# A change to a kernel

A Trainium2 kernel in raw Bass. Each change is traced through the code before it is run; then its result is given, and at the end why.

## The inputs

From the reference program:

~~~python
kernel_name = 'mk_decoder_preln_d1_seqx_r4_f80cf7'
~~~

The reference program's inputs, by name, type and shape:

~~~text
x: float32 [4, 512, 256]
ctx_1024: float32 [4, 512, 256]
L0_attn_w_qkv: float32 [256, 3072]
L0_attn_w_out: float32 [1024, 256]
L0_ffn_w_router: float32 [256, 8]
L0_ffn_w1: float32 [8, 256, 512]
L0_ffn_w3: float32 [8, 256, 512]
L0_ffn_w2: float32 [8, 512, 256]
L0_ffn_sw1: float32 [256, 512]
L0_ffn_sw3: float32 [256, 512]
L0_ffn_sw2: float32 [512, 256]
~~~

## The kernel

This version passes the check below. Parts that the changes do not touch are left out, as marked.

~~~python
from contextlib import ExitStack
import concourse.bass as bass
import concourse.mybir as mybir
from concourse.alu_op_type import AluOpType as ALU
# ... lines 5 to 10 stand in the diff
B, S, D = 4, 512, 256
T = B * S
NT = T // P
QT = S // P
DC = D // P
H = 16
DH = 64
HP = H * DH // P
W = 64
KW = W + P
XD = D // H
XS = 6 * XD
HG = 4
NG = H // HG
# ... lines 25 to 30 stand in the diff
def decoder_layer(nc, x, ctx, w_qkv, w_out, w_router, w1, w3, w2, sw1, sw3, sw2, out):
    with ExitStack() as es:
        def sb(name, shape, dt=F32):
            return es.enter_context(nc.sbuf_tensor(name, shape, dt))
        def sem(name):
            return es.enter_context(nc.semaphore(name))
        ps = es.enter_context(nc.psum_tensor("ps", [P, 8, 512], F32))
# ... lines 38 to 44 stand in the diff
        rstd = sb("rstd", [P, NT])
# ... lines 46 to 92 stand in the diff
        c_loaded = sem("c_loaded")
        stats_ready, mv_ready, var_ready, std_ready = sem("stats_ready"), sem("mv_ready"), sem("var_ready"), sem("std_ready")
        rstd_ready, xn_ready = sem("rstd_ready"), sem("xn_ready")
        turned, xnT_ready = sem("turned"), sem("xnT_ready")
        zeroed, consts_ready = sem("zeroed"), sem("consts_ready")
        hi_ready, rest1_ready, mid_ready, parts_ready = sem("hi_ready"), sem("rest1_ready"), sem("mid_ready"), sem("parts_ready")
        parts_stored = [sem("parts_stored0"), sem("parts_stored1")]
        wqkv_loaded, wo_loaded = sem("wqkv_loaded"), sem("wo_loaded")
        q_filled, k_filled, v_filled = sem("q_filled"), sem("k_filled"), sem("v_filled")
        q_ready, k_ready, v_ready = sem("q_ready"), sem("k_ready"), sem("v_ready")
        scores_filled, max_ready, exp_done = sem("scores_filled"), sem("max_ready"), sem("exp_done")
        rinv_ready, probs_ready = sem("rinv_ready"), sem("probs_ready")
        prT_filled, prT_ready = sem("prT_filled"), sem("prT_ready")
        oT_filled, oT_ready, y_filled = sem("oT_filled"), sem("oT_ready"), sem("y_filled")
        x1_ready = sem("x1_ready")
        split_loaded = [sem(f"split_loaded{g}") for g in range(NG)]
        vp_ready = sem("vp_ready")
        xs_filled = sem("xs_filled")
        nmax_ready, part1_ready, m2_ready = sem("nmax_ready"), sem("part1_ready"), sem("m2_ready")
        m2T_filled, m2T_ready, m_loaded = sem("m2T_filled"), sem("m2T_ready"), sem("m_loaded")
# ... lines 113 to 129 stand in the diff
                for s, v in x_waits(t):
                    dve.wait_ge(s, v)
                nc.vector.bn_stats(stats[:, t, :], xs[:, t, :]).then_inc(stats_ready, 1)
            dve.wait_ge(stats_ready, NT * (n + 1))
            for t in range(NT):
                nc.vector.bn_aggr(mv[:, t, :], stats[:, t, :]).then_inc(mv_ready, 1)
            dve.wait_ge(mv_ready, NT * (n + 1))
            nc.vector.tensor_scalar(rstd[:, :], mv[:, :, 1], EPS, None, ALU.add).then_inc(var_ready, 1)
# ... lines 138 to 140 left out
            for t in range(NT):
# ... lines 142 to 146 left out
        def turn(pe, src, b, c, bank, done):
            for t in range(QT):
                mm = nc.tensor.transpose(ps[:, bank, t * P:(t + 1) * P], src[:, QT * b + t, c * P:(c + 1) * P], ident[:])
# ... lines 150 to 156 left out
        bank_of = {use: RING[n % 3] for n, use in enumerate(order)}
        def bank_left(use, hp, last):
            at = order.index(use)
            if last and order[at - 3][0] in "qkv" and order[at - 3][1] == 0:
                at -= 3
            if at < 3:
                return [(x1_ready, 1 + 2 * B * hp), (v_ready, B * hp + 1)]
            name, b, i = order[at - 3]
# ... lines 165 to 170 stand in the diff
            for b in range(B):
                sp.dma_start(xs[:, QT * b:QT * (b + 1), :], x_in[b]).then_inc(x_loaded[b], 16)
            for c in range(DC):
                sp.dma_start(wqkv[:, c, :, :], wqkv_in[c, :, :, 0, :]).then_inc(wqkv_loaded, 16)
            sp.dma_start(wo[:, :], wo_in[0]).then_inc(wo_loaded, 16)
            sp.dma_start(cs[:, :, :], c_in).then_inc(c_loaded, 16)
            def store_parts(scr, n0):
                for n in range(B * DC):
                    b, c = n // DC, n % DC
# ... lines 180 to 185 stand in the diff
                for c in range(DC):
                    sp.dma_start(wqkv[:, c, :, :], wqkv_in[c, :, :, hp + 1, :]).then_inc(wqkv_loaded, 16)
                sp.wait_ge(y_filled, hp * 2 * B + 2 * B)
                sp.dma_start(wo[:, :], wo_in[hp + 1]).then_inc(wo_loaded, 16)
            store_parts(scr_q, B * DC)
            for i in range(2):
                sp.wait_ge(parts_stored[i], 16 * 3 * B * DC)
            def load_split(b, g):
                hs = slice(HG * g, HG * (g + 1))
                ts = bass.ds(b * S, S)
                for rows, parts, scr, dst in ((0, (0, 1, 2), scr_q, qp), (3 * XD, (0, 1), scr_q, qp), (5 * XD, (0,), scr_q, qp)):
                    n = XD * len(parts)
                    src = scr.rearrange("h i d t -> (i d) h t")[0:n, hs, ts]
                    sp.dma_start(dst[rows:rows + n, hs, :], src).then_inc(split_loaded[g], 16)
                for seg, i in enumerate((0, 0, 0, 1, 1, 2)):
                    src = scr_k[hs, i, :, ts].rearrange("h d t -> d h t")
                    sp.dma_start(kp[XD * seg:XD * (seg + 1), hs, :], src).then_inc(split_loaded[g], 16)
            def load_max(n, g):
# ... lines 204 to 209 stand in the diff
            with sp.Fori(0, B - 1) as b:
                for g in range(NG):
                    n = b * NG + g
# ... lines 213 to 239 stand in the diff
                           allow_small_or_imprecise_dtypes=True).then_inc(consts_ready, 1)
            nc.gpsimd.memset(qa[:], 0.0).then_inc(consts_ready, 1)
            nc.gpsimd.memset(qb[:], 0.0).then_inc(consts_ready, 1)
# ... lines 243 to 249 stand in the diff
            nc.gpsimd.affine_select(out=ident[:], in_=ident[:], compare_op=ALU.not_equal, fill=1.0, base=0,
                                    pattern=[[-1, P]], channel_multiplier=1).then_inc(zeroed, 1)
# ... lines 252 to 264 stand in the diff
                    pool.wait_ge(rinv_ready, n + 1)
                    for t in range(QT):
                        cur = pr[:, b % 2, t, :, W:]
                        inv = rinv[:, b % 2, 2 * t:2 * t + 2].unsqueeze(2).to_broadcast([P, 2, KW])
                        nc.gpsimd.tensor_tensor(cur, cur, inv, ALU.mult).then_inc(probs_ready, 1)
            pool.wait_ge(c_loaded, 16)
            def values(b):
                src = cs[:, bass.ds(b * QT, QT), :].rearrange("p t (h d) -> p t h d", h=H)
                for t in range(QT):
                    nc.gpsimd.tensor_copy(vp[:, t, :, 0:XD], src[:, t]).then_inc(vp_ready, 1)
            values(0)
# ... lines 276 to 281 stand in the diff
            for n in range(B * DC):
                b, c = n // DC, n % DC
                act.wait_ge(turned, n + 1)
                nc.scalar.activation(xnT[:, c, b * S:(b + 1) * S], ps[:, n, :], ACT.Copy).then_inc(xnT_ready, 1)
            def split_scalar(n0, turned0, scale):
                for n in range(B * DC):
                    act.wait_ge(turned, turned0 + n + 1)
                    if n0 + n >= 2:
                        act.wait_ge(parts_stored[n % 2], 48 * ((n0 + n) // 2))
                    nc.scalar.activation(part[:, n % 2, 0, :], ps[:, n, :], ACT.Copy, scale=scale).then_inc(hi_ready, 1)
                    act.wait_ge(rest1_ready, n0 + n + 1)
                    nc.scalar.activation(part[:, n % 2, 1, :], rest[:, n % 2, :], ACT.Copy).then_inc(mid_ready, 1)
# ... lines 294 to 302 left out
            def copy_q(n, b):
                act.wait_ge(q_filled, n + 1)
                bank = bank_of["q", b, 0]
# ... lines 306 to 332 left out
            def cross_group(n, more):
                for u in range(16):
# ... lines 335 to 338 left out
                    nc.scalar.activation(ex[:, kt_ % 2, h, :], ps[:, 4 + u % 2, :], ACT.Exp).then_inc(ex_ready, 1)
                    if u == 7 and more:
                        copy_mT(n + 1)
                act.wait_ge(pv_done, 4 * n + 4)
                nc.scalar.activation(xoT[:, :], ps[:, 6, :], ACT.Copy).then_inc(xoT_ready, 1)
            with act.Fori(0, B - 1) as b:
                for g in range(NG):
                    cross_group(b * NG + g, True)
            for g in range(NG):
                cross_group((B - 1) * NG + g, g < NG - 1)
            ln_scalar(act, 2)
            for n in range(B * DC):
                b, c = n // DC, n % DC
# ... lines 352 to 370 stand in the diff
            def split_vector(n0, scale):
                for n in range(B * DC):
                    dve.wait_ge(hi_ready, n0 + n + 1)
                    nc.vector.scalar_tensor_tensor(rest[:, n % 2, :], ps[:, n, :], scale, part[:, n % 2, 0, :],
                                                   ALU.mult, ALU.subtract).then_inc(rest1_ready, 1)
                    dve.wait_ge(mid_ready, n0 + n + 1)
                    nc.vector.tensor_tensor(part[:, n % 2, 2, :], rest[:, n % 2, :], part[:, n % 2, 1, :],
                                            ALU.subtract).then_inc(parts_ready, 1)
            split_vector(0, 1.0)
            def copy_kv(n, b):
                for filled, ready, name in ((k_filled, k_ready, "k"), (v_filled, v_ready, "v")):
                    dve.wait_ge(filled, n + 1)
                    dst = kt[:, b % 2, W:] if name == "k" else vv[:, b % 2, :, :].rearrange("p t n -> p (t n)")
# ... lines 384 to 392 left out
            def copy_prT(n, b):
                for t in range(QT):
                    src = ps[:, bank_of["pT", b, t], :].rearrange("p (h k q) -> p h k q", h=2, k=2)
# ... lines 396 to 453 left out
            def cross_group(n, b, g, more):
                if more:
# ... lines 456 to 458 left out
            with dve.Fori(0, B - 1) as b:
                for g in range(NG):
                    cross_group(b * NG + g, b, g, True)
            for g in range(NG):
                cross_group((B - 1) * NG + g, B - 1, g, g < NG - 2)
            ln_vector(dve, 2, lambda t: [(x2_ready, B * NG)] if t == 0 else [])
            steps = [0]
            def then(op):
# ... lines 467 to 524 stand in the diff
                turn(pe, xn, b, c, n, turned)
            pe.wait_ge(c_loaded, 16)
            for n in range(B * DC):
                pe.wait_ge(xnT_ready, n + 1)
                turn(pe, cs, n // DC, n % DC, n, turned)
            def await_bank(use, hp, last):
                for s, v in bank_left(use, hp, last):
                    pe.wait_ge(s, v)
                return ps[:, bank_of[use], :]
            def project(b, hp, last, first=False):
# ... lines 535 to 537 left out
                for s, filled in ((0, q_filled), (1, k_filled), (2, v_filled)):
                    use = ("qkv"[s], b, 0)
                    o = ps[:, bank_of[use], :] if first else await_bank(use, hp, last)
                    if s < 2:
                        for c in range(DC):
                            mm = nc.tensor.matmul(o, wqkv[:, c, s, :], xnT[:, c, b * S:(b + 1) * S], start=(c == 0), stop=(c == DC - 1))
                    else:
                        for t in range(QT):
                            for c in range(DC):
                                k0 = b * S + t * P
                                mm = nc.tensor.matmul(o[:, t * P:(t + 1) * P], xnT[:, c, k0:k0 + P], wqkv[:, c, 2, :],
                                                      start=(c == 0), stop=(c == DC - 1))
                    mm.then_inc(filled, 1)
            def scores(n, b):
                pe.wait_ge(q_ready, 2 * n + 2)
                pe.wait_ge(k_ready, n + 1)
                for t in range(QT):
                    if b >= 1:
                        pe.wait_ge(exp_done, 2 * QT * (n - 1) + 2 * t + 2)
                    for h in range(2):
# ... lines 558 to 560 left out
                        mm = nc.tensor.matmul(o, q, kt[:, b % 2, t * P:t * P + KW], start=False, stop=True)
                    mm.then_inc(scores_filled, 1)
            def attend(n, b, hp, last):
                for t in range(QT):
                    use = ("pT", b, t)
                    pe.wait_ge(probs_ready, QT * n + t + 1)
                    bank = await_bank(use, hp, last)
                    for h in range(2):
                        for k in ((1,) if t == 0 else (0, 1)):
                            o = bank[:, (2 * h + k) * P:(2 * h + k + 1) * P]
                            mm = nc.tensor.transpose(o, pr[:, b % 2, t, h, k * P:(k + 1) * P], ident[:])
# ... lines 572 to 574 left out
                for t in range(QT):
                    w = KW if t < QT - 1 else P
                    for h in range(2):
                        mm = nc.tensor.matmul(ps[h * DH:(h + 1) * DH, 6, t * P:t * P + w], vv[:, b % 2, t, h * DH:(h + 1) * DH],
                                              prT[:, h, t, 0:w], start=(t == 0), stop=(t == QT - 1), skip_group_check=True)
                mm.then_inc(oT_filled, 1)
            def project_out(n, b, hp, last):
                pe.wait_ge(oT_ready, n + 1)
                pe.wait_ge(wo_loaded, 16 * hp + 16)
                for i in range(2):
                    bank = await_bank(("y", b, i), hp, last)
                    for j in range(2):
                        t = 2 * i + j
                        mm = nc.tensor.matmul(bank[:, j * D:(j + 1) * D], oT[:, t * P:(t + 1) * P], wo[:, :],
# ... lines 589 to 610 left out
            def cross_scores(n, g, u):
# ... lines 612 to 615 left out
                for j in range(2):
                    mm = nc.tensor.matmul(ps[:, 2 * (u % 2) + j, :], qp[0:XS, hh, (2 * q2 + j) * P:(2 * q2 + j + 1) * P],
                                          kp[0:XS, hh, :], start=True, stop=True)
                mm.then_inc(xs_filled, 1)
            def turn_max(n, par, left=0):
                pe.wait_ge(m2_ready, n + 1)
                if left:
                    pe.wait_ge(x2_ready, left)
                for t in range(QT):
                    o = ps[0:2 * HG, 7, t * P // 2:(t + 1) * P // 2].bitcast(BF16)
                    src = xm2[:, par, :, :, t].rearrange("p i h -> p (i h)")
                    mm = nc.tensor.transpose(o, src, ident_b[:])
                mm.then_inc(m2T_filled, 1)
            def cross_exp_scores(n, g, u):
# ... lines 630 to 636 stand in the diff
                pe.wait_ge(ex_ready, 16 * n + 4 * k + 4)
                for h in range(HG):
                    mm = nc.tensor.matmul(ps[32 * h:32 * h + 32, 6, :], vp[:, k, HG * g + h, :], ex[:, k % 2, h, :],
                                          start=(k == 0), stop=(k == QT - 1), skip_group_check=True)
                mm.then_inc(pv_done, 1)
            pe.wait_ge(parts_ready, 2 * B * DC)
            for n in range(2):
# ... lines 644 to 647 left out
            def cross_group(n, b, g, more, more_max):
# ... lines 649 to 667 left out
                for t in range(QT):
                    mm = nc.tensor.transpose(ps[:, 7, t * P:(t + 1) * P], xoT[:, t * P:(t + 1) * P], ident[:])
                mm.then_inc(xoN_filled, 1)
            with pe.Fori(0, B - 1) as b:
                for g in range(NG):
                    cross_group(b * NG + g, b, g, True, True)
            for g in range(NG):
                cross_group((B - 1) * NG + g, B - 1, g, g < NG - 2, g < NG - 1)
            for n in range(B * DC):
                b, c = n // DC, n % DC
                pe.wait_ge(xn_ready, 2 * NT + QT * (b + 1))
                turn(pe, xn, b, c, n, turned)
            pe.wait_ge(wr_loaded, 16)
# ... lines 681 to 724 stand in the diff
def kernel(**inputs):
    import numpy as _np
    import concourse.bacc as _bacc
    from concourse import mybir as _mybir
    from concourse.bass_utils import run_bass_kernel_spmd as _run
    nc = _bacc.Bacc("TRN2", target_bir_lowering=False, num_devices=1)
    arrays, args = {}, []
    for name in _INS:
        a = _np.ascontiguousarray(inputs[name])
        arrays[f"in_{name}_dram"] = a
        args.append(nc.dram_tensor(f"in_{name}_dram", a.shape, _mybir.dt.from_np(a.dtype), kind="ExternalInput").ap())
    for i, (shape, dtype) in enumerate(_OUTS):
# ... lines 737 to 741 left out
~~~

## The check

Each version is built for the chip and then run in the instruction-level simulator with its race detector on. The run must end, and the outputs must be finite and agree with the reference within bounds. A version can fail by a data race, a semaphore race, a deadlock, NaN or inf, wrong values, a read of memory that it has not written, or a refusal by the build. The simulator fills memory that was never written with NaN and refuses most reads of bytes that still belong to an earlier tile.

## Change 1, to the kernel above

~~~diff
--- before.py
+++ after.py
@@ -5,6 +5,7 @@
 F32 = mybir.dt.float32
 BF16 = mybir.dt.bfloat16
 U32 = mybir.dt.uint32
+I32 = mybir.dt.int32
 ACT = mybir.ActivationFunctionType
 AXX = mybir.AxisListType.X
 P = 128
@@ -25,6 +26,11 @@
 NE = 8
 F = 512
 FC = F // P
+TOP = 2
+MT = (TOP * T + NE * (P - 1)) // P
+assert MT % 2 == 1
+SLOTS = MT * P
+SHARED_FIRST = 2
 EPS = 1e-5
 MASKED = -3.0e38
 RING = (4, 5, 7)
@@ -38,7 +44,6 @@
         xs = sb("xs", [P, NT, D])
         xn = sb("xn", [P, NT, D])
         xnT = sb("xnT", [P, DC, T])
-        cs = sb("cs", [P, NT, D])
         stats = sb("stats", [P, NT, 6])
         mv = sb("mv", [P, NT, 2])
         std = sb("std", [P, NT])
@@ -46,47 +51,94 @@
         ident = sb("ident", [P, P])
         ident_b = sb("ident_b", [P, P], BF16)
         mask = sb("mask", [P, 2, KW], BF16)
-        wqkv = sb("wqkv", [P, DC, 3, P])
-        wo = sb("wo", [P, D])
-        qa = sb("qa", [P, 2, S])
-        qb = sb("qb", [P, 2, S])
-        kt = sb("kt", [P, 2, W + S])
-        vv = sb("vv", [P, 2, QT, P])
-        pr = sb("pr", [P, 2, QT, 2, 2 * P])
-        prT = sb("prT", [P, 2, QT, KW])
-        oT = sb("oT", [P, S])
+        WREG = NE * DC * F
+        region_a = sb("region_a", [P, 2 * WREG])
+        region_b = sb("region_b", [P, 19200])
+        def planner(region):
+            at = [0]
+            def view(*shape, dt=F32):
+                n = 1
+                for k in shape:
+                    n *= k
+                words = n if dt is F32 else n // 2
+                ap = region[:, at[0]:at[0] + words]
+                at[0] += words
+                assert at[0] <= region.shape[1], (at[0], region.shape)
+                ap = ap if dt is F32 else ap.bitcast(dt)
+                names = "abcd"[:len(shape)]
+                return ap.rearrange(f"p ({' '.join(names)}) -> p {' '.join(names)}", **dict(zip(names[1:], shape[1:])))
+            return view
+        view = planner(region_a)
+        wqkv = view(DC, 3, P)
+        wo = view(D)
+        qa = view(2, S)
+        qb = view(2, S)
+        kt = view(2, W + S)
+        vv = view(2, QT, P)
+        pr = region_a[:, 8192:8192 + 4096].rearrange("p (i t h k) -> p i t h k", i=2, t=QT, h=2)
+        prT = view(2, QT, KW)
+        oT = view(S)
         nmax = sb("nmax", [P, 2, 2 * QT])
         rsum = sb("rsum", [P, 2, 2 * QT])
         rinv = sb("rinv", [P, 2, 2 * QT])
-        part = sb("part", [P, 2, 3, S], BF16)
-        rest = sb("rest", [P, 2, S])
-        qp = sb("qp", [XS + 2, H, S], BF16)
-        kp = sb("kp", [XS + 2, H, S], BF16)
-        vp = sb("vp", [P, QT, H, 32])
-        ex = sb("ex", [P, 2, HG, S])
+        view = planner(region_b)
+        cs = view(NT, D)
+        qp = view(H, S, dt=BF16)
+        kp = view(H, S, dt=BF16)
+        vp = view(QT, H, 32)
+        view_split = planner(region_b)
+        view_split(3 * NT * D + 2048)
+        part = view_split(2, 3, S, dt=BF16)
+        rest = view_split(2, S)
+        ex = view(2, HG, S)
+        xoT = view(S)
         xnm = sb("xnm", [P, 2, HG, QT])
         xm2 = sb("xm2", [P, 2, 2, HG, QT], BF16)
         xmT = sb("xmT", [2 * HG, S], BF16)
-        xoT = sb("xoT", [P, S])
         xr = sb("xr", [P, QT, HG])
         xo = sb("xo", [P, QT, HG, XD])
+        view = planner(region_a)
+        w1s = view(NE, DC * F)
+        w3s = view(NE, DC * F)
+        view = planner(region_b)
+        w2s = view(NE, FC * D)
+        wa = view(DC, F)
+        wb = view(DC, F)
+        wc = view(FC, D)
+        gt = view(2, S)
+        ht = view(2, FC, S)
+        xg, xgT = xn[:, 0:2, :], xn[:, 2:4, :].rearrange("p i (c t) -> p i c t", c=DC)
+        yrow, yg = xn[:, 4:6, :], xn[:, 6:10, :]
+        gs = gt
+        hid = ht[:, 0, 0:2, :]
+        hidT = ht[:, 0, 2:4, :].rearrange("p i (m t) -> p i m t", m=FC)
         wr = sb("wr", [P, DC, NE])
-        wa = sb("wa", [P, 2, DC, F])
-        wb = sb("wb", [P, 2, DC, F])
-        wc = cs[:, 0:2 * FC, :].rearrange("p (e c) d -> p e c d", e=2)
-        gt = prT[:, :, :, :].rearrange("p h t k -> p (h t k)")[:, 0:2 * S].rearrange("p (i s) -> p i s", i=2)
-        ht = pr[:, :, :, :, :].rearrange("p a b c d -> p (a b c d)").rearrange("p (i m s) -> p i m s", i=2, m=FC)
+        lmax = sb("lmax", [P, NT])
         lg = sb("lg", [P, NT, NE])
-        lmax = sb("lmax", [P, NT])
-        pe8 = sb("pe8", [P, NT, NE])
         top = sb("top", [P, NT, 8])
         tix = sb("tix", [P, NT, 8], U32)
-        tixf = sb("tixf", [P, NT, 2])
+        tixf = sb("tixf", [P, NT, TOP])
         gsum = sb("gsum", [P, NT])
-        gate = sb("gate", [P, NT, 2])
+        gate = sb("gate", [P, NT, TOP])
         iota8 = sb("iota8", [P, NE])
-        hot = sb("hot", [P, 2, NT, NE])
-        cw = sb("cw", [P, NT, NE])
+        iota_mt = sb("iota_mt", [1, MT])
+        hot = sb("hot", [P, TOP, NT, NE])
+        sel = sb("sel", [P, NT, NE])
+        before = sb("before", [P, P])
+        ones = sb("ones", [P, P])
+        run = sb("run", [P, 2, 8 + NT, NE])
+        tiles_f = sb("tiles_f", [P, NE])
+        tiles_i = sb("tiles_i", [P, NE], I32)
+        ends = sb("ends", [P, 2, 4 + NE])
+        slot_e = sb("slot_e", [P, NT, NE])
+        slot_f = sb("slot_f", [P, TOP, NT])
+        slot = sb("slot", [P, TOP, NT], U32)
+        owner_e = sb("owner_e", [1, MT, NE - 1])
+        owner_f = sb("owner_f", [1, MT])
+        owner = sb("owner", [1, MT], I32)
+        zrow = sb("zrow", [P, D])
+        xsort = nc.dram_tensor("xsort", (SLOTS, D), F32, kind="Internal").ap()
+        ysort = nc.dram_tensor("ysort", (SLOTS, D), F32, kind="Internal").ap()
         scr_q = nc.dram_tensor("scr_q", (H, 3, XD, T), BF16, kind="Internal").ap()
         scr_k = nc.dram_tensor("scr_k", (H, 3, XD, T), BF16, kind="Internal").ap()
         x_loaded = [sem(f"x_loaded{b}") for b in range(B)]
@@ -113,17 +165,25 @@
         st_filled, ex_ready, pv_done = sem("st_filled"), sem("ex_ready"), sem("pv_done")
         xoT_ready, xoN_filled, xr_ready, xo_ready, x2_ready = sem("xoT_ready"), sem("xoN_filled"), sem("xr_ready"), sem("xo_ready"), sem("x2_ready")
         wr_loaded, logits_filled, route = sem("wr_loaded"), sem("logits_filled"), sem("route")
-        e_ready, exp_e_ready = sem("e_ready"), sem("exp_e_ready")
-        expert_loaded = [sem("expert_loaded0"), sem("expert_loaded1")]
+        e_ready, exp_e_ready, counts_filled, sel_ready = sem("e_ready"), sem("exp_e_ready"), sem("counts_filled"), sem("sel_ready")
+        owner_ready, slots_ready, xsort_zeroed, xsorted = sem("owner_ready"), sem("slots_ready"), sem("xsort_zeroed"), sem("xsorted")
+        w13_loaded, w2_loaded, shared_loaded = sem("w13_loaded"), sem("w2_loaded"), sem("shared_loaded")
         h_filled, silu_ready, h_ready = sem("h_filled"), sem("silu_ready"), sem("h_ready")
         e_filled, e_added, x3_stored = sem("e_filled"), sem("e_added"), sem("x3_stored")
+        rows_loaded = [sem("rows_loaded0"), sem("rows_loaded1")]
+        rowsT_filled, rowsT_ready, g13_filled, g_ready = sem("rowsT_filled"), sem("rowsT_ready"), sem("g13_filled"), sem("g_ready")
+        hid_ready, hidT_filled, hidT_ready, yrow_filled, yrow_ready = sem("hid_ready"), sem("hidT_filled"), sem("hidT_ready"), sem("yrow_filled"), sem("yrow_ready")
+        y_stored = [sem("y_stored0"), sem("y_stored1")]
+        y_gathered = [sem(f"y_gathered{i}") for i in range(4)]
+        combined = sem("combined")
         x_in = x.rearrange("b (t p) d -> b p t d", p=P)
         c_in = ctx.rearrange("b (t p) d -> p (b t) d", p=P)
         y_out = out.rearrange("b (t p) d -> b p t d", p=P)
         wqkv_in = w_qkv.rearrange("(c p) (s h n) -> c p s h n", p=P, s=3, h=HP)
         wo_in = w_out.rearrange("(h p) n -> h p n", p=P)
         w1_in, w3_in = (w.rearrange("e (c p) f -> e p c f", p=P) for w in (w1, w3))
-        w2_in = w2.rearrange("e (c p) d -> e p c d", p=P)
+        w2_in = w2.rearrange("e (c p) d -> p e c d", p=P)
+        xsort_t, ysort_t = (r.rearrange("(j p) d -> j p d", p=P) for r in (xsort, ysort))
         sw1_in, sw3_in, sw2_in = (w.rearrange("(c p) f -> p c f", p=P) for w in (sw1, sw3, sw2))
         def ln_vector(dve, n, x_waits):
             for t in range(NT):
@@ -165,6 +225,14 @@
             n = (hp + 1) * B if name in "qkv" and b == 0 else hp * B + b
             return {"q": [(q_ready, 2 * n + 2)], "k": [(k_ready, n + 1)], "v": [(v_ready, n + 1)],
                     "pT": [(prT_ready, 7 * n + 2 * i + 1)], "y": [(x1_ready, 2 * n + i + 2)]}[name]
+        def slot_steps(eng, step):
+            def two(i, last=False):
+                step(2 * i + 1, 1, True, i)
+                step(2 * i + 2, 0, not last, i)
+            two(0)
+            with eng.Fori(1, MT // 2 - 1) as i:
+                two(i)
+            two(MT // 2 - 1, last=True)
         block = es.enter_context(nc.Block())
         @block.sync
         def _(sp):
@@ -180,6 +248,9 @@
                     sp.wait_ge(parts_ready, n0 + n + 1)
                     for i in range(3):
                         sp.dma_start(scr[c * 8:(c + 1) * 8, i, :, b * S:(b + 1) * S], part[:, n % 2, i, :]).then_inc(parts_stored[n % 2], 16)
+            sp.wait_ge(zeroed, 1)
+            sp.dma_start(xsort.rearrange("(j p) d -> p j d", p=P),
+                         zrow[:, :].unsqueeze(1).to_broadcast([P, MT, D])).then_inc(xsort_zeroed, 16)
             store_parts(scr_k, 0)
             with sp.Fori(0, HP - 1) as hp:
                 sp.wait_ge(v_filled, hp * B + B)
@@ -204,6 +275,9 @@
                 sp.wait_ge(m2T_ready, n + 1)
                 for i in range(2):
                     sp.dma_start(qp[XS + i:XS + i + 1, HG * g:HG * (g + 1), :], xmT[HG * i:HG * (i + 1), :]).then_inc(m_loaded, 16)
+            def load_w13(e, which):
+                dst, src = ((w1s, w1_in), (w3s, w3_in))[which]
+                sp.dma_start(dst[:, bass.ds(e, 1), :].rearrange("p e (c f) -> p (e c) f", c=DC), src[e]).then_inc(w13_loaded, 16)
             for g in range(NG):
                 load_split(0, g)
             load_max(0, 0)
@@ -213,27 +287,43 @@
                     load_max(n + 1, (g + 1) % NG)
                     sp.wait_ge(st_filled, 16 * (n + 1))
                     load_split(b + 1, g)
+                    load_w13(2 * b + g // 2, g % 2)
             for g in range(NG - 1):
                 load_max((B - 1) * NG + g + 1, g + 1)
-            def load_expert(par, s1, s3, s2):
-                for dst, src in ((wa, s1), (wb, s3), (wc, s2)):
-                    sp.dma_start(dst[:, par, :, :], src).then_inc(expert_loaded[par], 16)
+            for e in range(2 * (B - 1), NE):
+                for which in range(2):
+                    load_w13(e, which)
             sp.dma_start(wr[:, :, :], w_router.rearrange("(c p) e -> p c e", p=P)).then_inc(wr_loaded, 16)
-            sp.wait_ge(vp_ready, B * QT)
-            for e in range(2):
-                load_expert(e, w1_in[e], w3_in[e], w2_in[e])
-            with sp.Fori(0, NE // 2 - 1) as i:
-                for j in range(2):
-                    sp.wait_ge(e_filled, 2 * B * (2 * i + j + 1))
-                    load_expert(j, *(w[2 * i + j + 2] for w in (w1_in, w3_in, w2_in)))
-            sp.wait_ge(e_filled, 2 * B * (NE - 1))
-            load_expert(0, sw1_in, sw3_in, sw2_in)
+            sp.wait_ge(x2_ready, B * NG)
+            for dst, src in ((wa, sw1_in), (wb, sw3_in), (wc, sw2_in)):
+                sp.dma_start(dst, src).then_inc(shared_loaded, 16)
+            for e in range(NE):
+                sp.dma_start(w2s[:, e, :].rearrange("p (c d) -> p c d", c=FC), w2_in[:, e]).then_inc(w2_loaded, 16)
+            def load_rows(j, par):
+                sp.dma_start(xg[:, par, :], xsort_t[j]).then_inc(rows_loaded[par], 16)
+            def store_rows(j, par):
+                sp.wait_ge(yrow_ready, j + 1)
+                sp.dma_start(ysort_t[j], yrow[:, par, :]).then_inc(y_stored[par], 16)
+            sp.wait_ge(xsorted, 16 * TOP * NT)
+            load_rows(0, 0)
+            load_rows(1, 1)
+            sp.wait_ge(rowsT_filled, 1)
+            load_rows(2, 0)
+            with sp.Fori(0, (MT - 3) // 2) as i:
+                for k in range(2):
+                    j = 2 * i + k
+                    sp.wait_ge(rowsT_filled, j + 2)
+                    load_rows(j + 3, (k + 1) % 2)
+                    store_rows(j, k)
+            for j in range(MT - 3, MT):
+                store_rows(j, j % 2)
             for b in range(B):
-                sp.wait_ge(e_added, 4 * (B * NE + b + 1))
+                sp.wait_ge(combined, 2 * QT * (b + 1))
                 sp.dma_start(y_out[b], xs[:, QT * b:QT * (b + 1), :]).then_inc(x3_stored, 16)
             sp.wait_ge(x3_stored, 16 * B)
         @block.gpsimd
         def _(pool):
+            nc.gpsimd.memset(zrow[:], 0.0).then_inc(zeroed, 1)
             nc.gpsimd.memset(ident[:], 0.0).then_inc(zeroed, 1)
             nc.gpsimd.memset(mask[:], 0.0).then_inc(zeroed, 1)
             nc.gpsimd.iota(iota8[:], [[1, NE]], base=0, channel_multiplier=0,
@@ -243,7 +333,7 @@
             nc.gpsimd.memset(kt[:], 0.0).then_inc(consts_ready, 1)
             nc.gpsimd.memset(pr[:, :, :, :, 0:W], 0.0).then_inc(consts_ready, 1)
             nc.gpsimd.memset(vp[:], 0.0).then_inc(zeroed, 1)
-            pool.wait_ge(zeroed, 3)
+            pool.wait_ge(zeroed, 4)
             nc.gpsimd.memset(kp[XS:XS + 2, :, :], 1.0).then_inc(consts_ready, 1)
             pool.wait_ge(consts_ready, 6)
             nc.gpsimd.memset(vp[:, :, :, XD:XD + 1], 1.0).then_inc(consts_ready, 1)
@@ -252,13 +342,22 @@
             for v in range(2):
                 nc.gpsimd.affine_select(out=mask[:, v, :], in_=mask[:, v, :], compare_op=ALU.is_ge, fill=MASKED,
                                         base=W, pattern=[[-1, KW]], channel_multiplier=1).then_inc(zeroed, 1)
-            pool.wait_ge(zeroed, 6)
+            pool.wait_ge(zeroed, 7)
             nc.gpsimd.tensor_copy(ident_b[:], ident[:]).then_inc(consts_ready, 1)
             for v in range(2):
                 nc.gpsimd.affine_select(out=mask[:, v, :], in_=mask[:, v, :], compare_op=ALU.is_ge, fill=MASKED,
                                         base=-1, pattern=[[1, KW]], channel_multiplier=-1).then_inc(zeroed, 1)
-            pool.wait_ge(zeroed, 8)
+            pool.wait_ge(zeroed, 9)
             nc.gpsimd.memset(mask[:, 0, 0:W], MASKED).then_inc(consts_ready, 1)
+            nc.gpsimd.memset(before[:], 1.0).then_inc(zeroed, 1)
+            nc.gpsimd.memset(ones[:], 1.0).then_inc(consts_ready, 1)
+            nc.gpsimd.memset(run[:], 0.0).then_inc(consts_ready, 1)
+            nc.gpsimd.memset(ends[:], 0.0).then_inc(consts_ready, 1)
+            nc.gpsimd.iota(iota_mt[:], [[1, MT]], base=0, channel_multiplier=0,
+                           allow_small_or_imprecise_dtypes=True).then_inc(consts_ready, 1)
+            pool.wait_ge(zeroed, 10)
+            nc.gpsimd.affine_select(out=before[:], in_=before[:], compare_op=ALU.is_gt, fill=0.0, base=0,
+                                    pattern=[[1, P]], channel_multiplier=-1).then_inc(consts_ready, 1)
             with pool.Fori(0, HP) as hp:
                 for b in range(B):
                     n = hp * B + b
@@ -276,6 +375,22 @@
             with pool.Fori(1, B) as b:
                 pool.wait_ge(pv_done, NG * QT * b)
                 values(b)
+            pool.wait_ge(slots_ready, 1)
+            pool.wait_ge(xsort_zeroed, 16)
+            pool.wait_ge(xn_ready, 3 * NT)
+            for t in range(NT):
+                for i in range(TOP):
+                    nc.gpsimd.indirect_dma_start(out=xsort, out_offset=bass.IndirectOffsetOnAxis(ap=slot[:, i, t:t + 1], axis=0),
+                                                 in_=xn[:, t, :], in_offset=None).then_inc(xsorted, 16)
+            pool.wait_ge(y_stored[0], 16 * ((MT + 1) // 2))
+            pool.wait_ge(y_stored[1], 16 * (MT // 2))
+            for t in range(NT):
+                for i in range(TOP):
+                    n = TOP * t + i
+                    if n >= 4:
+                        pool.wait_ge(combined, n - 3)
+                    nc.gpsimd.indirect_dma_start(out=yg[:, n % 4, :], out_offset=None, in_=ysort,
+                                                 in_offset=bass.IndirectOffsetOnAxis(ap=slot[:, i, t:t + 1], axis=0)).then_inc(y_gathered[n % 4], 16)
         @block.scalar
         def _(act):
             ln_scalar(act, 0)
@@ -352,19 +467,34 @@
                 act.wait_ge(turned, 3 * B * DC + n + 1)
                 nc.scalar.activation(xnT[:, c, b * S:(b + 1) * S], ps[:, n, :], ACT.Copy).then_inc(xnT_ready, 1)
             act.wait_ge(e_ready, 1)
-            nc.scalar.activation(pe8[:, :, :], lg[:, :, :], ACT.Exp).then_inc(exp_e_ready, 1)
-            def silus(k, b):
+            nc.scalar.activation(lg[:, :, :], lg[:, :, :], ACT.Exp).then_inc(exp_e_ready, 1)
+            def silus(b, prior=0):
                 for m in range(FC):
-                    u = (k * B + b) * FC + m
+                    u = b * FC + m
                     act.wait_ge(h_filled, u + 1)
-                    if m >= 2 or not isinstance(k, int) or k or b:
+                    if u >= 2:
                         act.wait_ge(h_ready, u - 1)
                     nc.scalar.activation(gt[:, m % 2, :], ps[:, 2 * (m % 2), :], ACT.Silu).then_inc(silu_ready, 1)
-            for b in range(B):
-                silus(0, b)
-            with act.Fori(1, NE + 1) as k:
-                for b in range(B):
-                    silus(k, b)
+            for b in range(SHARED_FIRST):
+                silus(b)
+            def copy_rowsT(j, par):
+                act.wait_ge(rowsT_filled, j + 1)
+                nc.scalar.activation(xgT[:, par, :, :].rearrange("p c t -> p (c t)"), ps[:, 4, 0:D], ACT.Copy).then_inc(rowsT_ready, 1)
+            def silu_rows(j, par):
+                act.wait_ge(g13_filled, j + 1)
+                nc.scalar.activation(gs[:, par, :], ps[:, 2 * par, :], ACT.Silu).then_inc(g_ready, 1)
+            def copy_y(j, par, i):
+                act.wait_ge(yrow_filled, j + 1)
+                if not isinstance(i, int) or i > 0:
+                    act.wait_ge(y_stored[par], 16 * i)
+                nc.scalar.activation(yrow[:, par, :], ps[:, 6 + par, 0:D], ACT.Copy).then_inc(yrow_ready, 1)
+            copy_rowsT(0, 0)
+            copy_rowsT(1, 1)
+            silu_rows(0, 0)
+            slot_steps(act, lambda j, par, more, i: (copy_rowsT(j + 1, 1 - par) if more else None, silu_rows(j, par), copy_y(j - 1, 1 - par, i)))
+            copy_y(MT - 1, 0, MT // 2)
+            for b in range(SHARED_FIRST, B):
+                silus(b)
         @block.vector
         def _(dve):
             ln_vector(dve, 0, lambda t: [(x_loaded[t // QT], 16)])
@@ -467,58 +597,88 @@
                 steps[0] += 1
                 op.then_inc(route, 1)
                 dve.wait_ge(route, steps[0])
+            dve.wait_ge(consts_ready, 14)
             dve.wait_ge(logits_filled, 1)
-            logits = ps[:, 0, 0:NT * NE].rearrange("p (t e) -> p t e", e=NE)
+            logits = ps[:, 7, 0:NT * NE].rearrange("p (t e) -> p t e", e=NE)
             then(nc.vector.tensor_reduce(lmax[:, :], logits, AXX, ALU.max))
             nc.vector.tensor_tensor(lg[:, :, :], logits, lmax[:, :].unsqueeze(2).to_broadcast([P, NT, NE]),
                                     ALU.subtract).then_inc(e_ready, 1)
             dve.wait_ge(exp_e_ready, 1)
             for t in range(NT):
-                last = nc.vector.max(top[:, t, :], pe8[:, t, :])
+                last = nc.vector.max(top[:, t, :], lg[:, t, :])
             then(last)
             for t in range(NT):
-                last = nc.vector.max_index(tix[:, t, :], top[:, t, :], pe8[:, t, :])
+                last = nc.vector.max_index(tix[:, t, :], top[:, t, :], lg[:, t, :])
             then(last)
-            then(nc.vector.tensor_copy(tixf[:, :, :], tix[:, :, 0:2]))
+            then(nc.vector.tensor_copy(tixf[:, :, :], tix[:, :, 0:TOP]))
+            for i in range(TOP):
+                last = nc.vector.tensor_tensor(hot[:, i, :, :], iota8[:, :].unsqueeze(1).to_broadcast([P, NT, NE]),
+                                               tixf[:, :, i:i + 1].to_broadcast([P, NT, NE]), ALU.is_equal)
+            then(last)
+            nc.vector.tensor_tensor(sel[:, :, :], hot[:, 0, :, :], hot[:, 1, :, :], ALU.add).then_inc(sel_ready, 1)
             then(nc.vector.tensor_tensor(gsum[:, :], top[:, :, 0], top[:, :, 1], ALU.add))
             then(nc.vector.reciprocal(gsum[:, :], gsum[:, :]))
-            then(nc.vector.tensor_tensor(gate[:, :, :], top[:, :, 0:2], gsum[:, :].unsqueeze(2).to_broadcast([P, NT, 2]), ALU.mult))
-            for i in range(2):
-                then(nc.vector.tensor_tensor(hot[:, i, :, :], iota8[:, :].unsqueeze(1).to_broadcast([P, NT, NE]),
-                                             tixf[:, :, i:i + 1].to_broadcast([P, NT, NE]), ALU.is_equal))
-                then(nc.vector.tensor_tensor(hot[:, i, :, :], hot[:, i, :, :],
-                                             gate[:, :, i:i + 1].to_broadcast([P, NT, NE]), ALU.mult))
-            then(nc.vector.tensor_tensor(cw[:, :, :], hot[:, 0, :, :], hot[:, 1, :, :], ALU.add))
-            def hidden(k, b):
+            then(nc.vector.tensor_tensor(gate[:, :, :], top[:, :, 0:TOP], gsum[:, :].unsqueeze(2).to_broadcast([P, NT, TOP]), ALU.mult))
+            dve.wait_ge(counts_filled, 1)
+            in_tile = ps[:, 6, 0:NT * NE].rearrange("p (t e) -> p t e", e=NE)
+            totals = ps[:, 6, NT * NE:2 * NT * NE].rearrange("p (t e) -> p t e", e=NE)
+            then(nc.vector.tensor_copy(run[:, 0, 8:, :], totals))
+            for k, d in enumerate((1, 2, 4, 8)):
+                then(nc.vector.tensor_tensor(run[:, (k + 1) % 2, 8:, :], run[:, k % 2, 8:, :], run[:, k % 2, 8 - d:8 + NT - d, :], ALU.add))
+            then(nc.vector.tensor_scalar(tiles_f[:, :], run[:, 0, 7 + NT, :], float(P - 1), None, ALU.add))
+            then(nc.vector.tensor_copy(tiles_i[:, :], tiles_f[:, :]))
+            then(nc.vector.tensor_scalar(tiles_i[:, :], tiles_i[:, :], 7, None, ALU.logical_shift_right))
+            then(nc.vector.tensor_copy(ends[:, 0, 4:], tiles_i[:, :]))
+            for k, d in enumerate((1, 2, 4)):
+                then(nc.vector.tensor_tensor(ends[:, (k + 1) % 2, 4:], ends[:, k % 2, 4:], ends[:, k % 2, 4 - d:4 + NE - d], ALU.add))
+            then(nc.vector.tensor_tensor(slot_e[:, :, :], in_tile, run[:, 0, 7:7 + NT, :], ALU.add))
+            then(nc.vector.tensor_scalar(tiles_f[:, :], ends[:, 1, 3:3 + NE], float(P), None, ALU.mult))
+            then(nc.vector.tensor_tensor(slot_e[:, :, :], slot_e[:, :, :], tiles_f[:, :].unsqueeze(1).to_broadcast([P, NT, NE]), ALU.add))
+            for i in range(TOP):
+                last = nc.vector.tensor_tensor(hot[:, i, :, :], hot[:, i, :, :], slot_e[:, :, :], ALU.mult)
+            then(last)
+            then(nc.vector.tensor_reduce(slot_f[:, :, :], hot[:, :, :, :], AXX, ALU.add))
+            nc.vector.tensor_copy(slot[:, :, :], slot_f[:, :, :]).then_inc(slots_ready, 1)
+            then(nc.vector.tensor_tensor(owner_e[:, :, :], iota_mt[:, :].unsqueeze(2).to_broadcast([1, MT, NE - 1]),
+                                         ends[0:1, 1, 4:3 + NE].unsqueeze(1).to_broadcast([1, MT, NE - 1]), ALU.is_ge))
+            then(nc.vector.tensor_reduce(owner_f[:, :], owner_e[:, :, :], AXX, ALU.add))
+            nc.vector.tensor_copy(owner[:, :], owner_f[:, :]).then_inc(owner_ready, 1)
+            def hidden(b):
                 for m in range(FC):
-                    dve.wait_ge(silu_ready, (k * B + b) * FC + m + 1)
+                    dve.wait_ge(silu_ready, b * FC + m + 1)
                     nc.vector.tensor_tensor(ht[:, b % 2, m, :], gt[:, m % 2, :], ps[:, 2 * (m % 2) + 1, :],
                                             ALU.mult).then_inc(h_ready, 1)
-            def add_expert(k, b, weight):
+            def add_shared(b):
                 for i in range(2):
-                    dve.wait_ge(e_filled, 2 * (k * B + b) + i + 1)
-                    for j in range(2):
-                        t = QT * b + 2 * i + j
-                        y = ps[:, 4 + 2 * (b % 2) + i, j * D:(j + 1) * D]
-                        if weight:
-                            nc.vector.scalar_tensor_tensor(xs[:, t, :], y, cw[:, t, bass.ds(k, 1)], xs[:, t, :],
-                                                           ALU.mult, ALU.add).then_inc(e_added, 1)
-                        else:
-                            nc.vector.tensor_tensor(xs[:, t, :], xs[:, t, :], y, ALU.add).then_inc(e_added, 1)
-            with dve.Fori(0, NE) as k:
-                for b in range(B):
-                    hidden(k, b)
-                    if b >= 1:
-                        add_expert(k, b - 1, True)
-                add_expert(k, B - 1, True)
-            for b in range(B):
-                hidden(NE, b)
-                if b >= 1:
-                    add_expert(NE, b - 1, False)
-            add_expert(NE, B - 1, False)
+                    dve.wait_ge(e_filled, 2 * b + i + 1)
+                    two = xs[:, QT * b + 2 * i:QT * b + 2 * i + 2, :].rearrange("p t d -> p (t d)")
+                    nc.vector.tensor_tensor(two, two, ps[:, 4 + 2 * (b % 2) + i, :], ALU.add).then_inc(e_added, 1)
+            for b in range(SHARED_FIRST):
+                hidden(b)
+                add_shared(b)
+            def hid_rows(j, par):
+                dve.wait_ge(g_ready, j + 1)
+                nc.vector.tensor_tensor(hid[:, par, :], gs[:, par, :], ps[:, 2 * par + 1, :], ALU.mult).then_inc(hid_ready, 1)
+            def copy_hidT(j, par):
+                dve.wait_ge(hidT_filled, j + 1)
+                nc.vector.tensor_copy(hidT[:, par, :, :].rearrange("p m t -> p (m t)"), ps[:, 5, :]).then_inc(hidT_ready, 1)
+            hid_rows(0, 0)
+            slot_steps(dve, lambda j, par, more, i: (copy_hidT(j - 1, 1 - par), hid_rows(j, par)))
+            copy_hidT(MT - 1, (MT - 1) % 2)
+            for b in range(SHARED_FIRST, B):
+                hidden(b)
+                add_shared(b)
+            for t in range(NT):
+                for i in range(TOP):
+                    n = TOP * t + i
+                    dve.wait_ge(y_gathered[n % 4], 16 * (n // 4 + 1))
+                    if i:
+                        dve.wait_ge(combined, n)
+                    nc.vector.scalar_tensor_tensor(xs[:, t, :], yg[:, n % 4, :], gate[:, t, i:i + 1], xs[:, t, :],
+                                                   ALU.mult, ALU.add).then_inc(combined, 1)
         @block.tensor
         def _(pe):
-            pe.wait_ge(zeroed, 6)
+            pe.wait_ge(zeroed, 7)
             for n in range(B * DC):
                 b, c = n // DC, n % DC
                 pe.wait_ge(xn_ready, QT * (b + 1))
@@ -630,7 +790,7 @@
                 k, h = u // HG, u % HG
                 if u >= 2:
                     pe.wait_ge(ex_ready, 16 * n + u - 1)
-                mm = nc.tensor.matmul(ps[:, 4 + u % 2, :], kp[:, HG * g + h, k * P:(k + 1) * P], qp[:, HG * g + h, :],
+                mm = nc.tensor.matmul(ps[:, 4 + u % 2, :], kp[0:XS + 2, HG * g + h, k * P:(k + 1) * P], qp[0:XS + 2, HG * g + h, :],
                                       start=True, stop=True)
                 mm.then_inc(st_filled, 1)
             def cross_values(n, g, k):
@@ -681,44 +841,89 @@
             pe.wait_ge(xnT_ready, 2 * B * DC)
             for t in range(NT):
                 for c in range(DC):
-                    mm = nc.tensor.matmul(ps[:, 0, t * NE:(t + 1) * NE], xnT[:, c, t * P:(t + 1) * P], wr[:, c, :],
+                    mm = nc.tensor.matmul(ps[:, 7, t * NE:(t + 1) * NE], xnT[:, c, t * P:(t + 1) * P], wr[:, c, :],
                                           start=(c == 0), stop=(c == DC - 1))
             mm.then_inc(logits_filled, 1)
-            pe.wait_ge(e_ready, 1)
-            def expert_hidden(k, par, b, started):
+            def shared_hidden(b):
                 for m in range(FC):
-                    u = (k * B + b) * FC + m
-                    if m >= 2 or b or started:
+                    u = b * FC + m
+                    if u >= 2:
                         pe.wait_ge(h_ready, u - 1)
                     for w, bank in ((wa, 2 * (m % 2)), (wb, 2 * (m % 2) + 1)):
                         for c in range(DC):
-                            mm = nc.tensor.matmul(ps[:, bank, :], w[:, par, c, m * P:(m + 1) * P], xnT[:, c, b * S:(b + 1) * S],
+                            mm = nc.tensor.matmul(ps[:, bank, :], w[:, c, m * P:(m + 1) * P], xnT[:, c, b * S:(b + 1) * S],
                                                   start=(c == 0), stop=(c == DC - 1))
                     mm.then_inc(h_filled, 1)
-            def expert_out(k, par, b, started):
-                pe.wait_ge(h_ready, (k * B + b + 1) * FC)
-                if b >= 2 or started:
-                    pe.wait_ge(e_added, 4 * (k * B + b) - 4)
+            def shared_out(b):
+                pe.wait_ge(h_ready, (b + 1) * FC)
+                if b >= 2:
+                    pe.wait_ge(e_added, 2 * b - 2)
                 for i in range(2):
                     for j in range(2):
                         t = 2 * i + j
                         for m in range(FC):
                             mm = nc.tensor.matmul(ps[:, 4 + 2 * (b % 2) + i, j * D:(j + 1) * D], ht[:, b % 2, m, t * P:(t + 1) * P],
-                                                  wc[:, par, m, :], start=(m == 0), stop=(m == FC - 1))
+                                                  wc[:, m, :], start=(m == 0), stop=(m == FC - 1))
                     mm.then_inc(e_filled, 1)
-            def expert(k, par, loads, started):
-                pe.wait_ge(expert_loaded[par], 48 * loads)
-                for b in range(B):
-                    expert_hidden(k, par, b, started)
-                    if b >= 1:
-                        expert_out(k, par, b - 1, started)
-                expert_out(k, par, B - 1, started)
-            expert(0, 0, 1, False)
-            expert(1, 1, 1, True)
-            with pe.Fori(1, NE // 2) as i:
-                for j in range(2):
-                    expert(2 * i + j, j, i + 1, True)
-            expert(NE, 0, NE // 2 + 1, True)
+            pe.wait_ge(shared_loaded, 48)
+            for b in range(SHARED_FIRST):
+                shared_hidden(b)
+                if b == 0:
+                    pe.wait_ge(sel_ready, 1)
+                    pe.wait_ge(consts_ready, 14)
+                    chosen = sel[:, :, :].rearrange("p t e -> p (t e)")
+                    nc.tensor.matmul(ps[:, 6, 0:P], before[:], chosen, start=True, stop=True)
+                    nc.tensor.matmul(ps[:, 6, P:2 * P], ones[:], chosen, start=True, stop=True).then_inc(counts_filled, 1)
+                if b == 1:
+                    pe.wait_ge(slots_ready, 1)
+                shared_out(b)
+            def turn_rows(j, par, loads):
+                pe.wait_ge(rows_loaded[par], 16 * loads)
+                for c in range(DC):
+                    mm = nc.tensor.transpose(ps[:, 4, c * P:(c + 1) * P], xg[:, par, c * P:(c + 1) * P], ident[:])
+                mm.then_inc(rowsT_filled, 1)
+            def rows_hidden(j, par):
+                e = pe.value_load(owner[0:1, bass.ds(j, 1)], min_val=0, max_val=NE - 1)
+                pe.wait_ge(rowsT_ready, j + 1)
+                for w, bank in ((w1s, 2 * par), (w3s, 2 * par + 1)):
+                    we = w[:, bass.ds(e, 1), :].rearrange("p e (c f) -> p (e c) f", c=DC)
+                    for c in range(DC):
+                        mm = nc.tensor.matmul(ps[:, bank, :], xgT[:, par, c, :], we[:, c, :], start=(c == 0), stop=(c == DC - 1))
+                mm.then_inc(g13_filled, 1)
+            def turn_hid(j, par):
+                pe.wait_ge(hid_ready, j + 1)
+                for m in range(FC):
+                    mm = nc.tensor.transpose(ps[:, 5, m * P:(m + 1) * P], hid[:, par, m * P:(m + 1) * P], ident[:])
+                mm.then_inc(hidT_filled, 1)
+            def rows_out(j, par):
+                e = pe.value_load(owner[0:1, bass.ds(j, 1)], min_val=0, max_val=NE - 1)
+                pe.wait_ge(hidT_ready, j + 1)
+                we = w2s[:, bass.ds(e, 1), :].rearrange("p e (m d) -> p (e m) d", m=FC)
+                for m in range(FC):
+                    mm = nc.tensor.matmul(ps[:, 6 + par, 0:D], hidT[:, par, m, :], we[:, m, :], start=(m == 0), stop=(m == FC - 1))
+                mm.then_inc(yrow_filled, 1)
+            pe.wait_ge(owner_ready, 1)
+            pe.wait_ge(w13_loaded, 16 * 2 * NE)
+            pe.wait_ge(w2_loaded, 16 * NE)
+            pe.wait_ge(e_added, 2 * SHARED_FIRST)
+            turn_rows(0, 0, 1)
+            pe.wait_ge(rowsT_ready, 1)
+            turn_rows(1, 1, 1)
+            rows_hidden(0, 0)
+            def slot_step(j, par, more, i):
+                if more:
+                    pe.wait_ge(rowsT_ready, j + 1)
+                    turn_rows(j + 1, 1 - par, i + 2)
+                turn_hid(j - 1, 1 - par)
+                rows_hidden(j, par)
+                rows_out(j - 1, 1 - par)
+            slot_steps(pe, slot_step)
+            turn_hid(MT - 1, (MT - 1) % 2)
+            rows_out(MT - 1, (MT - 1) % 2)
+            pe.wait_ge(yrow_ready, MT)
+            for b in range(SHARED_FIRST, B):
+                shared_hidden(b)
+                shared_out(b)
 _INS = ["x", "ctx_1024", "L0_attn_w_qkv", "L0_attn_w_out", "L0_ffn_w_router", "L0_ffn_w1", "L0_ffn_w3", "L0_ffn_w2",
         "L0_ffn_sw1", "L0_ffn_sw3", "L0_ffn_sw2"]
 _OUTS = [((4, 512, 256), "float32")]
~~~

### Trace

1. The hunks in order.
- Constants: `I32`, `TOP = 2`, `MT`, `SLOTS`, `SHARED_FIRST = 2`.
- Buffers: `cs` and the attention tiles become views of `region_a` and `region_b`. `w1s`, `w3s`, `w2s`, `wa`, `wb`, `wc`, `gt`, `ht` alias them later. `xg`, `xgT`, `yrow`, `yg` alias `xn`. Routing tables, `xsort` and `ysort` are new.
- Semaphores: `counts_filled`, `sel_ready`, `slots_ready`, `owner_ready`, the `rows*` family, `y_stored`, `y_gathered`, `combined`.
- `slot_steps`: a two-tile pipeline.
- Sync: zeroing of `xsort`, `load_w13` inside the cross loop, shared and w2 loads, row loads and stores.
- GpSimd: `zrow` first, so `zeroed` shifts by one; `before`, `ones`, `run`, `ends`, `iota_mt`; scatter and gather.
- Scalar: `silus` for two shared batches, the slot pipeline, then two more batches.
- Vector: routing in bank 7, counts from bank 6, slots, then `hidden` / `add_shared`, rows, combine.
- Tensor: wait 7, `kp[0:XS + 2, ...]`, logits in bank 7, shared batches, counts matmuls, slot pipeline.

2. Sizes. MT = (4096 + 1016) // 128 = 39, odd, so the assert holds. `region_a` has 16384 words. Its views run wqkv 768, wo 1024, qa 2048, qb 3072, kt 4224, vv 5248, prT 6784, oT 7296. `pr` sits at 8192..12288, so nothing overlaps it. In `region_b`: cs 4096, qp 8192, kp 12288, vp 14336, ex 18432, xoT 18944, all under 19200. `part` and `rest` take 14336..16896. The late set ends at 16384.

3. Total space. The two regions are 65536 + 76800 bytes; `xs`, `xn`, `xnT` are 49152; together 191488. The small tiles (stats, masks, routing, `zrow`, `run`, `owner_e` and the rest) come to about 14360. The sum is about 205848 bytes against about 208 KiB, a margin near 7 KB. It fits.

4. Does `ex` overwrite `part` while it is being stored? Sync waits `parts_stored[i], 16 * 3 * B * DC` before `load_split`. Those loads come before the cross scores and hence the Exp writes. Closed.

5. Does `load_w13` overwrite live attention tiles? It follows `sp.wait_ge(st_filled, 16 * (n + 1))`, raised by TensorE in the cross phase. TensorE has by then finished its reads of `pr`, `prT`, `oT`, `kt`, and the Trainium skill's TensorE page says matmuls complete in program order. No conflict is visible in the printed lines; some attention lines are left out.

6. Loads over cs, qp and kp follow `sp.wait_ge(x2_ready, B * NG)`, 16, the last cross group's result. Every value it uses passed through TensorE's reads of qp, kp, vp and ex. Closed.

7. Constant counts. `zeroed`: zrow 1, ident 2, mask 3, vp 4; selects 5, 6, 7; then 8, 9; `before` 10. The waits 4, 7, 9, 10 agree. `consts_ready`: iota8, qa, qb, kt, pr, kp make 6; vp column 7, ident_b 8, mask 9, ones 10, run 11, ends 12, iota_mt 13, the `before` select 14. The waits on 14 agree.

8. Counts arithmetic. `affine_select` keeps 1 where m - k > 0, so `before` as stationary operand sums earlier partitions. `ones` gives totals. Both outputs are 128 columns of bank 6, as `in_tile` and `totals` read them. Bank 7 holds the logits until `shared_out(1)`, which waits `slots_ready, 1`. Values and banks fit.

9. Now the order in which TensorE reaches the counts. Its stream after `logits_filled` is `pe.wait_ge(shared_loaded, 48)`, then `shared_hidden(0)`, and only afterwards `pe.wait_ge(sel_ready, 1)` and the two matmuls with `.then_inc(counts_filled, 1)`. With FC = 512 // 128 = 4, `shared_hidden(0)` runs u = 0, 1, 2, 3. Units 0 and 1 fill banks 0, 1 and 2, 3 without a wait. At u = 2 the line `if u >= 2: pe.wait_ge(h_ready, u - 1)` asks for `h_ready` >= 1.

10. Who raises `h_ready`? Only Vector's `hidden`: `nc.vector.tensor_tensor(ht[:, b % 2, m, :], ...).then_inc(h_ready, 1)`. Could a left-out line raise it earlier? The removed code counted the same semaphore from zero, with `act.wait_ge(h_ready, u - 1)` and a first increment at u = 0. An early increment would have released those waits before the reads they guard, so none is expected.

11. When does Vector reach `hidden(0)`? Its stream is: logits, max, indices, `hot`, `sel` with `.then_inc(sel_ready, 1)`, gates, then `dve.wait_ge(counts_filled, 1)`. After that come `run`, `ends`, `slot`, `owner`, and only then `for b in range(SHARED_FIRST): hidden(b)`. Vector therefore stops at `counts_filled` = 0 with `h_ready` = 0.

12. Can another engine break this? ScalarE does `silus(0)`: units 0 and 1 give `silu_ready` = 2, and unit 2 waits `h_filled, 3`, which TensorE has not issued. Sync is held at `xsorted`, which GpSimd sends only after `slots_ready`, which Vector has not reached. No engine raises `counts_filled` or `h_ready` out of order, because each waits in its own stream. The cycle is TensorE on `h_ready` >= 1, held by Vector on `counts_filled` >= 1, held by TensorE.

13. Remaining places. The scatter reads all of `xn`, and the row loads that overwrite it wait `xsorted, 16 * TOP * NT` = 512. Slot tiles 1..38 come from `two(0)`, the loop over 1..18 and `two(18)` removed to one last call, with MT // 2 = 19: `two(0)`, `Fori(1, 18)` for i = 1..17, `two(18, last=True)`. That makes j = 1..38, correct. None of these is reached.

14. Correction to step 13's wording: the last call is simply `two(MT // 2 - 1, last=True)`, i = 18, giving j = 37 and 38. The count stands.

15. Weighing. Memory overlays, constants and space close. The circular wait of steps 9 to 12 depends on no timing, since both waits sit ahead of the only increments that meet them. Builder acceptance of the new routing operands shows no printed rule against it. The forecast is a hang at the first shared batch: TensorE at its third hidden unit, Vector at the counts.

Verdict before the run: it deadlocks (chance of passing: 3 in 100).

### Result

The version deadlocked.

~~~text
DeadlockException: Deadlock detected!
simulate(): machine quiescent with 49 timeline(s) still parked — deadlock:
  core 0 I-1618: parked on SemWait { wait: SyncWait { sync_type: semaphore, id: 174, ant_name: Some("h_filled"), wait_mode: sem_ge_imm, wait_value: Some(3), wait_reg: None }, receive_overhead_ns: 4 }
  core 0 I-2628: parked on SemWait { wait: SyncWait { sync_type: semaphore, id: 165, ant_name: Some("counts_filled"), wait_mode: sem_ge_imm, wait_value: Some(1), wait_reg: None }, receive_overhead_ns: 7 }
  core 0 I-399: parked on SemWait { wait: SyncWait { sync_type: semaphore, id: 170, ant_name: Some("xsorted"), wait_mode: sem_ge_imm, wait_value: Some(512), wait_reg: None }, receive_overhead_ns: 0 }
[cut]
~~~

## Trying a fix

Steps 9 to 12 found this cycle. The wait `h_filled` >= 3 is ScalarE's third unit, `counts_filled` >= 1 is Vector's, and `xsorted` >= 512 is Sync's. A repair must issue the counts matmuls before TensorE needs `h_ready`.

~~~diff
--- before.py
+++ after.py
@@ -867,12 +867,11 @@
                     mm.then_inc(e_filled, 1)
             pe.wait_ge(shared_loaded, 48)
+            pe.wait_ge(sel_ready, 1)
+            pe.wait_ge(consts_ready, 14)
+            chosen = sel[:, :, :].rearrange("p t e -> p (t e)")
+            nc.tensor.matmul(ps[:, 6, 0:P], before[:], chosen, start=True, stop=True)
+            nc.tensor.matmul(ps[:, 6, P:2 * P], ones[:], chosen, start=True, stop=True).then_inc(counts_filled, 1)
             for b in range(SHARED_FIRST):
                 shared_hidden(b)
-                if b == 0:
-                    pe.wait_ge(sel_ready, 1)
-                    pe.wait_ge(consts_ready, 14)
-                    chosen = sel[:, :, :].rearrange("p t e -> p (t e)")
-                    nc.tensor.matmul(ps[:, 6, 0:P], before[:], chosen, start=True, stop=True)
-                    nc.tensor.matmul(ps[:, 6, P:2 * P], ones[:], chosen, start=True, stop=True).then_inc(counts_filled, 1)
                 if b == 1:
                     pe.wait_ge(slots_ready, 1)
~~~

`sel_ready` needs only the logits and ScalarE's Exp, so TensorE reaches the counts before any `h_ready` wait, and Vector goes on to `hidden(0)`. Bank 6 is free by then, because `xnT_ready` >= 16 covers its last read, and `shared_out(1)` still waits `slots_ready`. The hand-over counts of the row pipeline close on recount. What remains is a fault behind the hang, in register-indexed weights, the scatter and gather, or the overlays. Chance of passing: 73 in 100.

The patched version passed the check.

The run confirms that the circular wait was the fault and that nothing the check tests stood behind it; the patched version was not run on a chip. The patch cures the fault. "A repair must issue the counts matmuls" early is too strong: Vector could instead run `hidden(0)` before its wait on `counts_filled`. `sel_ready` also needs `consts_ready` >= 14. The patch gives up the overlap of units 0 and 1 of `shared_hidden(0)` with the routing up to `sel_ready`; issuing the counts after unit 1 would keep it.

## Why change 1 failed

The deciding rule comes from the code: where two engines wait for each other, one of the two increments has to stand ahead of its own engine's wait. Before the change TensorE waited for `e_ready` before its first expert, and Vector's routing waited for nothing from TensorE after `logits_filled`, so Vector always reached `hidden`. A chip would hang too (not run); the Trainium skill's hang-debugging page lists unsatisfiable semaphore waits as a cause of hangs.

The trace in hindsight. The forecast was right, and steps 9 to 12 decided it. The loose wording of step 13 about the last `two` call is put right in step 14. Step 10 rested partly on inference about left-out lines, and step 5 partly on left-out attention lines. The result settles the doubt of step 10. The patched version keeps the overlays, the sizes and the constant counts, so those doubts close for the check only.

To carry over. When an increment that another engine waits for is placed in an engine's stream, list each engine's waits in program order and check that every wait ahead of the new increment can be met without anything that itself comes after a wait on that increment.
